# Graph attention network: one two-head layer, then three single-head layers

A Trainium2 kernel in raw Bass, and a series of changes to it. Each change is traced through the code, then its result is given.

Each attention layer walks units of up to 2304 edges (`CAP`) that end in one block of 125 nodes, with buffers such as `edges`, `rows_in`, `own`, `onehot` and `rescale` doubled by the parity `h`. GpSimd gathers source rows, ScalarE builds masks and applies `Exp`, VectorE takes maxima and forms logits and weighted rows, and TensorE transposes, expands node values to edges, sums rows per node and projects the result. The sums of one unit stay in `ps_acc` until `finish` in the next unit multiplies `acc` by the factor in `rescale[1 - h]` and adds them to it. `ps_acc` also holds the transposed maxima, and in the first layer `ps_out` is one bank shared by the transposed result, the projection and the edge scores. Counting semaphores order the engines, and `own_steps` makes VectorE wait for each of its own chained instructions.

## The inputs

The reference program's inputs, by name, type and shape:

~~~text
x: float32 [12500, 64]
src: int32 [212500]
dst: int32 [212500]
edge_attr_64: float32 [212500, 64]
L0_gnn_W: float32 [64, 128]
L0_gnn_attn_l: float32 [2, 64]
L0_gnn_attn_r: float32 [2, 64]
L0_gnn_bn_gamma: float32 [64]
L0_gnn_bn_beta: float32 [64]
L1_gnn_W1: float32 [64, 64]
L1_gnn_a1s: float32 [64]
L1_gnn_a1d: float32 [64]
L1_gnn_b1: float32 [64]
L1_gnn_W2: float32 [64, 64]
L1_gnn_a2s: float32 [64]
L1_gnn_a2d: float32 [64]
L1_gnn_b2: float32 [64]
L1_gnn_W3: float32 [64, 64]
L1_gnn_a3s: float32 [64]
L1_gnn_a3d: float32 [64]
L1_gnn_b3: float32 [64]
~~~

## The kernel

This version passes the check below. Parts that the changes do not touch are left out, as marked.

~~~python
from contextlib import ExitStack
import concourse.bass as bass
from concourse import mybir
F32 = mybir.dt.float32
I32 = mybir.dt.int32
BF16 = mybir.dt.bfloat16
ALU = mybir.AluOpType
ACT = mybir.ActivationFunctionType
AX = mybir.AxisListType
P = 128
D = 64
NB = 125
Q = 18
CAP = P * Q
GROUP = 4
BANK = 512
CHUNKS = -(-Q // GROUP)
SLOPE = 0.2
EPS = 1e-5
BIG = float(2 ** 80)
ROW = D + 2
def bcast(ap, axis, count):
    wide = ap.unsqueeze(axis)
    shape = list(wide.shape)
    shape[axis] = count
    return wide.to_broadcast(shape)
def chunk_cols(g):
    return range(g * GROUP, min((g + 1) * GROUP, Q))
class Constants:
    def __init__(self, nc, ctx):
        def sb(name, shape, dt=F32):
            return ctx.enter_context(nc.sbuf_tensor(name, shape, dt))
        self.ident = sb("ident", [P, P])
        self.ones = sb("ones", [P, P])
        self.iota_nodes = sb("iota_nodes", [P, NB])
        self.eps = sb("eps", [P, 1])
        self.last_unit = sb("last_unit", [1, 1], I32)
        self.nc = nc
        self.taken = []
    def sem(self, name):
        self.taken.append(self.nc.alloc_semaphore(name=name))
        return self.taken[-1]
    def end_phase(self):
        self.nc.clear_and_free_semaphores(self.taken)
        self.nc.all_engine_barrier()
        self.taken = []
def wait_apart(eng, sem, value, passed):
    eng.wait_ge(sem, value)
    eng.sem_inc(passed, 1)
def own_steps(eng, chain, base=0):
    count = {}
    def step(ins, signal=None):
        signal, before = (chain, base) if signal is None else (signal, 0)
        count[id(signal)] = count.get(id(signal), 0) + 1
        ins.then_inc(signal, 1)
        eng.wait_ge(signal, before + count[id(signal)])
    step.taken = lambda: count[id(chain)]
    return step
def list_units(nc, con, dst, unit_ints, unit_floats, n_nodes, n_edges):
# ... lines 60 to 65 left out
    with ExitStack() as ctx:
        def sb(name, shape, dt=F32):
            return ctx.enter_context(nc.sbuf_tensor(name, shape, dt))
        def ps(name):
            return ctx.enter_context(nc.psum_tensor(name, [P, BANK], F32))
# ... lines 71 to 113 left out
        MADE = 13
        with nc.Block() as block:
            @block.sync
            def _(sp):
                def rows_of(off):
                    return dst[off:off + n_edges].rearrange("(p j) -> p j", p=rows)
                sp.dma_start(dst_rows[:, :], rows_of(0)).then_inc(dst_loaded, 16)
                sp.dma_start(dst_next[:, :], rows_of(1)).then_inc(dst_loaded, 16)
                sp.wait_ge(list_made, 4)
                sp.dma_start(unit_ints.rearrange("(p c) k -> p c k", p=P), ints[:, :, :]).then_inc(stored, 16)
                sp.dma_start(unit_floats.rearrange("(p c) k -> p c k", p=P), floats[:, :, :]).then_inc(stored, 16)
                sp.wait_ge(stored, 32)
            @block.gpsimd
            def _(gp):
                def iota(out, pattern, base=0, channel=0):
                    gp.iota(out, pattern, base=base, channel_multiplier=channel,
                            allow_small_or_imprecise_dtypes=True).then_inc(const_made, 1)
                def where(out, compare, fill, base, n, column=-1):
                    gp.affine_select(out=out, in_=out, compare_op=compare, fill=fill, base=base,
                                     pattern=[[column, n]], channel_multiplier=-column
                                     ).then_inc(const_made, 1)
# ... lines 135 to 219 left out
def layer_norm_relu(e, step, con, x, out, square, small, nb, to_act, from_act):
    mean, var, rstd = small
    step(e.tensor_reduce(mean, x, AX.X, ALU.add))
    step(e.tensor_scalar(mean, mean, 1.0 / D, None, ALU.mult))
    step(e.tensor_tensor(out, x, bcast(mean, 2, D), ALU.subtract), to_act)
    e.wait_ge(from_act, 1)
    step(e.tensor_reduce(var, square, AX.X, ALU.add), to_act)
    e.wait_ge(from_act, 2)
    step(e.reciprocal(rstd, rstd))
    step(e.tensor_tensor(out, out, bcast(rstd, 2, D), ALU.mult), to_act)
def layer_norm_act(ac, con, out, final, square, small, to_act, from_act, seen):
    mean, var, rstd = small
    ac.wait_ge(to_act, seen + 1)
    ac.activation(square, out, ACT.Square).then_inc(from_act, 1)
    ac.wait_ge(to_act, seen + 2)
    ac.activation(rstd, var, ACT.Sqrt, bias=con.eps[0:NB, 0:1], scale=1.0 / D).then_inc(from_act, 1)
    ac.wait_ge(to_act, seen + 3)
    ac.activation(final, out, ACT.Relu).then_inc(from_act, 1)
# ... lines 238 to 273 left out
def first_nodes(nc, con, x, attn_l, attn_r, w, table, heads, n_nodes):
    nb = n_nodes // NB
    with ExitStack() as ctx:
        def sb(name, shape, dt=F32):
            return ctx.enter_context(nc.sbuf_tensor(name, shape, dt))
        def ps(name):
            return ctx.enter_context(nc.psum_tensor(name, [P, BANK], F32))
# ... lines 281 to 296 left out
            def _(sp):
                sp.dma_start(xs[:, :, :], x.rearrange("(p b) d -> p b d", p=NB)).then_inc(loaded, 16)
                sp.dma_start(ws[:, :], w).then_inc(w_loaded, 16)
                for k, a in enumerate((attn_l, attn_r)):
                    sp.dma_start(wp[:, k, :], a.rearrange("h d -> (h d)").partition_broadcast(D)
                                 ).then_inc(w_loaded, 16)
                sp.wait_ge(products_copied, groups)
                sp.dma_start(table.rearrange("(p b) d -> p b d", p=NB), rows_out[:, :, :]).then_inc(stored, 16)
                sp.wait_ge(stored, 16)
            @block.vector
            def _(ve):
                step = own_steps(ve, chain)
                ve.wait_ge(w_loaded, 48)
                step(ve.tensor_tensor(wp[:, :, :], wp[:, :, :], bcast(ws[:, :], 1, 2), ALU.mult))
                step(ve.tensor_reduce(wa[:, :], wp[:, :, :].rearrange("p k (h d) -> p (k h) d", h=heads), AX.X,
                                      ALU.add), wa_made)
                ve.wait_ge(loaded, 16)
                layer_norm_relu(ve, step, con, xs[:, :, :], hs[:, :, :], sq[:, :, :], small, nb, to_act, from_act)
            @block.scalar
            def _(ac):
                layer_norm_act(ac, con, hs[:, :, :], rows_out[:, :, 0:D], sq[:, :, :], small, to_act, from_act, 0)
                node_products_copy(ac, ps_t, ps_o, h_t, rows_out[:, :, D:], 2 * heads, nb, turned, turned_copied,
                                   multiplied, products_copied)
            @block.tensor
            def _(te):
                te.wait_ge(wa_made, 1)
                node_products_pe(te, con, rows_out, ps_t, ps_o, h_t, wa[:, :], 2 * heads, nb, from_act, 3, turned,
                                 turned_copied, multiplied, products_copied)
def extend_weights(nc, sb, name, w, a_src, a_dst):
    return sb(name + "_wx", [D, ROW]), sb(name + "_as", [D, D]), sb(name + "_ad", [D, D]), sb(name + "_wp", [D, D])
def load_extended(sp, ext, w, a_src, a_dst, loaded):
    wx, a_s, a_d, _ = ext
    sp.dma_start(wx[:, 0:D], w).then_inc(loaded, 16)
    sp.dma_start(a_s[:, :], a_src.partition_broadcast(D)).then_inc(loaded, 16)
    sp.dma_start(a_d[:, :], a_dst.partition_broadcast(D)).then_inc(loaded, 16)
def make_extended(ve, step, ext):
    wx, a_s, a_d, wp = ext
    for k, a in enumerate((a_s, a_d)):
        step(ve.tensor_tensor(wp[:, :], wx[:, 0:D], a[:, :], ALU.mult))
        step(ve.tensor_reduce(wx[:, D + k:D + k + 1], wp[:, :], AX.X, ALU.add))
def middle_nodes(nc, con, x, h0, gamma, beta, w, a_src, a_dst, x_mid, table, n_nodes):
    nb = n_nodes // NB
    with ExitStack() as ctx:
        def sb(name, shape, dt=F32):
            return ctx.enter_context(nc.sbuf_tensor(name, shape, dt))
        def ps(name):
            return ctx.enter_context(nc.psum_tensor(name, [P, BANK], F32))
# ... lines 344 to 361 left out
        def by_feature(t):
            return t[:, :, :].rearrange("p b d -> p d b")
# ... lines 364 to 396 left out
            def _(ac):
                ac.wait_ge(centred, 1)
                ac.activation(sq[:, :, :], hs[:, :, :], ACT.Square).then_inc(squared, 1)
                ac.wait_ge(summed, 2)
                ac.activation(root[:, :], ps_stat[0:NB, 0:D], ACT.Sqrt, bias=con.eps[0:NB, 0:1],
                              scale=1.0 / n_nodes).then_inc(rooted, 1)
                layer_norm_act(ac, con, hs[:, :, :], hs[:, :, :], sq[:, :, :], small, to_act, from_act, 0)
                node_products_copy(ac, ps_t, ps_o, h_t, rows_out, ROW, nb, turned, turned_copied,
                                   multiplied, products_copied)
            @block.tensor
            def _(te):
                for k in range(2):
                    te.wait_ge(part_made, k + 1)
                    te.matmul(ps_stat[0:NB, 0:D], con.ones[0:NB, 0:NB], part[:, :]).then_inc(summed, 1)
                te.wait_ge(w_made, 4)
                node_products_pe(te, con, hs, ps_t, ps_o, h_t, ext[0][:, :], ROW, nb, from_act, 3, turned,
                                 turned_copied, multiplied, products_copied)
def attention_layer(nc, con, name, units, src, dst, table, out, edge_attr=None, attn_l=None, w_out=None,
                    bias=None, residual=None, next_weights=None):
    unit_ints, unit_floats = units
    first = edge_attr is not None
    heads = 2 if first else 1
    row = D + 2 * heads
    part = D + 1
    vals = 2 * heads
    out_cols = D if (first or residual is not None) else ROW
    OUT_LAG = 3 if residual is None else 2
    PARTS = 3
    SCORE_AT = BANK // 2
    PROJ_AT = P
    MAX_AT = BANK // 2
    with ExitStack() as ctx:
        def sb(tag, shape, dt=F32):
            return ctx.enter_context(nc.sbuf_tensor(f"{name}_{tag}", shape, dt))
        def ps(tag):
            return ctx.enter_context(nc.psum_tensor(f"{name}_{tag}", [P, BANK], F32))
        def sem(tag):
            return con.sem(f"{name}_{tag}")
        def two(make, tag, *args):
            return [make(f"{tag}{k}", *args) for k in range(2)]
# ... lines 437 to 453 left out
        max_state = sb("max_state", [NB, heads])
        rescale = two(sb, "rescale", [NB, heads])
        node_vals = sb("node_vals", [NB, vals])
        rest = sb("rest", [NB, vals])
# ... lines 458 to 465 left out
        result_t = sb("result_t", [heads * D, NB])
        if first:
            edges = two(sb, "edges", [P, Q, D])
            pairs_t = sb("pairs_t", [P, Q // 2, P])
# ... lines 470 to 476 left out
        else:
            bias_sb = sb("bias_sb", [NB, D])
            self_row = sb("self_row", [NB, part])
            self_max = sb("self_max", [NB, 1])
            if residual is not None:
                res_sb = two(sb, "res_sb", [NB, D])
            else:
# ... lines 484 to 489 left out
        rows_taken = two(sem, "rows_taken")
        store_int_loaded, w_loaded, w_made, state_set = (
            sem("store_int_loaded"), sem("w_loaded"), sem("w_made"), sem("state_set"))
        chain = sem("chain")
        passed_sp, passed_gp, passed_te = sem("passed_sp"), sem("passed_gp"), sem("passed_te")
        local_made, onehot_built, turned, onehot_copied, mask_made = (
            sem("local_made"), sem("onehot_built"), sem("turned"), sem("onehot_copied"), sem("mask_made"))
        pairs_turned, pairs_copied, scored, scores_copied, scores_ready = (
            sem("pairs_turned"), sem("pairs_copied"), sem("scored"), sem("scores_copied"), sem("scores_ready"))
        masked_made, columns_maxed, maxima_turned = (
            sem("masked_made"), sem("columns_maxed"), sem("maxima_turned"))
        split_made, expanded, logits_made, weights_made = (
            sem("split_made"), sem("expanded"), sem("logits_made"), sem("weights_made"))
        rows_weighted, aggregated = sem("rows_weighted"), sem("aggregated")
        result_made, result_turned, result_copied, projected, out_made = (
            sem("result_made"), sem("result_turned"), sem("result_copied"), sem("projected"), sem("out_made"))
        def last_pair(eng):
            last = eng.value_load(con.last_unit[0:1, 0:1], min_val=0, max_val=unit_ints.shape[0] - 3)
            return eng.snap(last // 2)
        def unit_pairs(eng):
            return eng.snap(last_pair(eng) + 1)
        with nc.Block() as block:
            @block.sync
            def _(sp):
                last = last_pair(sp)
                pairs = sp.snap(last + 1)
                def node0_of(ints):
                    return sp.value_load(ints[0:1, 0:1], min_val=0, max_val=table.shape[0] - NB)
                def window(array, edge0):
                    return array[bass.ds(edge0, CAP)].rearrange("(p t) -> p t", p=P)
                def wait_used(sem, value, wait):
                    if wait:
                        wait_apart(sp, sem, value, passed_sp)
                def load_unit(u, h, k, wait):
# ... lines 524 to 532 left out
                    sp.dma_start(unit_par[h][:, :], unit_floats[bass.ds(u, 1), :].to_broadcast([P, 4])
                                 ).then_inc(meta_loaded[h], 16)
                    if first:
                        sp.dma_start(edges[h][:, :, :], edge_attr[bass.ds(edge0, CAP), :]
                                     .rearrange("(p t) d -> p t d", p=P)).then_inc(edges_loaded[h], 16)
                    sp.dma_start(own[h][:, :], table[bass.ds(node0, NB), :]).then_inc(own_loaded[h], 16)
                def load_residual(n, h):
                    if residual is not None:
                        node0 = node0_of(unit_int[h])
                        if not (isinstance(n, int) and n == 0):
                            wait_apart(sp, out_made, n, passed_sp)
                        sp.dma_start(res_sb[h][:, :], residual[bass.ds(node0, NB), :]
                                     ).then_inc(res_loaded[h], 16)
                def store(u, h, k):
                    sp.dma_start(store_int[:, :], unit_ints[bass.ds(u, 1), :]).then_inc(store_int_loaded, 16)
                    wait_apart(sp, store_int_loaded, 16 * u + 16, passed_sp)
                    node0 = node0_of(store_int)
                    wait_apart(sp, stored[1 - h], 16 * k + 32 + 16 * h, passed_sp)
                    wait_apart(sp, out_made, u + OUT_LAG, passed_sp)
                    sp.dma_start(out[bass.ds(node0, NB), :], out_sb[h][:, :]).then_inc(stored[h], 16)
                if first:
                    for half in range(2):
                        sp.dma_start(w_cols[half * D:(half + 1) * D, :], w_out).then_inc(w_loaded, 16)
# ... lines 556 to 563 left out
                for h in range(2):
                    sp.sem_inc(stored[h], 32)
                sp.sem_inc(res_loaded[1], 16)
                load_unit(0, 0, 0, False)
                load_unit(1, 1, 0, False)
# ... lines 569 to 579 left out
                for h in range(2):
                    wait_apart(sp, idx_loaded[h], 16 * pairs + 16, passed_sp)
                    wait_apart(sp, meta_loaded[h], 32 * pairs + 32, passed_sp)
                    wait_apart(sp, own_loaded[h], 16 * pairs + 16, passed_sp)
                    if first:
                        wait_apart(sp, edges_loaded[h], 16 * pairs + 16, passed_sp)
                    wait_apart(sp, stored[h], 16 * pairs + 32, passed_sp)
            @block.gpsimd
            def _(gp):
                pairs = unit_pairs(gp)
                with gp.Fori(0, pairs) as i:
                    for h in range(2):
                        gp.wait_ge(rows_taken[h], i + 1)
                        wait_apart(gp, idx_loaded[h], 16 * i + 16, passed_gp)
                        for t in range(Q):
                            gp.indirect_dma_start(rows_in[h][:, t, :], None, table[:, :],
                                                  bass.IndirectOffsetOnAxis(ap=idx[h][:, t:t + 1], axis=0)
                                                  ).then_inc(gathered[h], 16)
            @block.vector
            def _(ve):
                pairs = unit_pairs(ve)
                STEPS = 20 if first else 23
                ve.wait_ge(w_loaded, 5 * 16 if first else 4 * 16 if next_weights else 16)
                if first:
                    step = own_steps(ve, w_made)
                    step(ve.tensor_tensor(al[:, :], al[:, :], w_cols[:, :], ALU.mult))
                    step(ve.tensor_reduce(wl[:, :], al[:, :].rearrange("p (h d) -> p h d", h=heads), AX.X,
                                          ALU.add))
                    step(ve.memset(pair_w[:, :], 0.0))
                    step(ve.tensor_copy(pair_w[0:D, 0:heads], wl[0:D, :]))
                    step(ve.tensor_copy(pair_w[D:P, heads:2 * heads], wl[D:P, :]))
                elif next_weights:
                    make_extended(ve, own_steps(ve, w_made), ext)
                step = own_steps(ve, state_set)
                step(ve.memset(acc[:, :], 0.0))
                step(ve.memset(rescale[1][:, :], 0.0))
                step(ve.memset(max_state[:, :], 0.0))
                step(ve.memset(ps_acc[0:NB, 0:heads * part], 0.0))
                if residual is not None:
                    step(ve.memset(res_sb[1][:, :], 0.0))
                step(ve.memset(ps_out[:, :], 0.0))
                ve.sem_inc(result_turned, 1)
                def build_onehot(n, k, h):
                    ve.wait_ge(meta_loaded[h], 32 * k + 32)
                    ve.tensor_scalar(dst_local[:, :], dst_ids[h][:, :], unit_par[h][:, 0:1], None,
                                     ALU.subtract).then_inc(local_made, 1)
                    ve.wait_ge(local_made, n + 1)
                    ve.tensor_tensor(onehot[h][:, :, :], bcast(con.iota_nodes[:, :], 1, Q),
                                     bcast(dst_local[:, :], 2, NB), ALU.is_equal).then_inc(onehot_built, 1)
                def finish(i, h, n, step):
                    ve.wait_ge(weights_made, 2 * n + 2)
                    for hd in range(heads):
                        span = slice(hd * part, (hd + 1) * part)
                        step(ve.scalar_tensor_tensor(acc[:, span], acc[:, span], rescale[1 - h][:, hd:hd + 1],
                                                     ps_acc[0:NB, span], ALU.mult, ALU.add))
                    step(ve.tensor_scalar(inverse[:, :], acc[:, D::part], 1e-16, None, ALU.add))
                    step(ve.reciprocal(inverse[:, :], inverse[:, :]))
                    if first:
                        step(ve.tensor_scalar(result[:, 0:D], acc[:, 0:D], inverse[:, 0:1], None, ALU.mult))
                        ve.tensor_scalar(result[:, D:2 * D], acc[:, part:part + D], inverse[:, 1:2], None,
                                         ALU.mult).then_inc(result_made, 1)
                        return
                    ve.scalar_tensor_tensor(result[:, :], acc[:, 0:D], inverse[:, 0:1], bias_sb[:, :],
                                            ALU.mult, ALU.add).then_inc(result_made, 1)
                    if residual is not None:
                        ve.wait_ge(result_made, n + 1)
                        ve.wait_ge(res_loaded[1 - h], 16 * i + 16)
                        ve.wait_ge(stored[1 - h], 16 * i + 16 + 16 * h)
                        ve.tensor_tensor(out_sb[1 - h][:, :], result[:, :], res_sb[1 - h][:, :], ALU.add
                                         ).then_inc(out_made, 1)
                def begin(h, step):
                    carries, begins, low = (unit_par[h][0:NB, k:k + 1] for k in (1, 2, 3))
                    step(ve.tensor_copy(node_vals[:, 0:heads], own[h][:, D + heads:row]))
                    if first:
                        step(ve.tensor_scalar(max_before[:, :], max_state[:, :], carries, low, ALU.mult, ALU.add))
                        return
                    step(ve.tensor_tensor(self_max[:, :], own[h][:, D:D + 1], own[h][:, D + 1:D + 2], ALU.add))
                    step(ve.scalar_tensor_tensor(self_max[:, :], self_max[:, :], SLOPE, self_max[:, :],
                                                 ALU.mult, ALU.max))
                    step(ve.tensor_scalar(self_max[:, :], self_max[:, :], begins, None, ALU.mult))
                    step(ve.scalar_tensor_tensor(max_before[:, :], max_state[:, :], carries, self_max[:, :],
                                                 ALU.mult, ALU.add))
                def begin_sums(h, step):
                    carries, begins = (unit_par[h][0:NB, k:k + 1] for k in (1, 2))
                    ve.tensor_scalar(self_row[:, 0:D], own[h][:, 0:D], begins, None, ALU.mult)
                    step(ve.tensor_copy(self_row[:, D:part], begins))
                    step(ve.scalar_tensor_tensor(acc[:, :], acc[:, :], carries, self_row[:, :],
                                                 ALU.mult, ALU.add))
                def weigh(i, h, n, k_next, step):
                    ve.wait_ge(gathered[h], 16 * Q * i + 16 * Q)
                    ve.wait_ge(own_loaded[h], 16 * i + 16)
                    if first:
                        ve.wait_ge(scores_copied, n + 1)
                        ve.wait_ge(edges_loaded[h], 16 * i + 16)
                        ve.tensor_tensor(scores_sum[:, :, :], edge_scores[:, :, :], rows_in[h][:, :, D:D + heads],
                                         ALU.add).then_inc(scores_ready, 1)
                        ve.tensor_tensor(edges[h][:, :, :], edges[h][:, :, :], rows_in[h][:, :, 0:D], ALU.add
                                         ).then_inc(rows_taken[h], 1)
                    begin(h, step)
                    for hd in range(heads):
                        ve.wait_ge(masked_made, heads * n + hd + 1)
                        ve.tensor_reduce(column_max[:, hd, :], masked[:, hd, :, :].rearrange("p t n -> p n t"),
                                         AX.X, ALU.max).then_inc(columns_maxed, 1)
                    ve.wait_ge(maxima_turned, n + 1)
                    step(ve.tensor_reduce(max_src[:, :], ps_acc[0:NB, MAX_AT:MAX_AT + heads * P]
                                          .rearrange("p (h e) -> p h e", h=heads), AX.X, ALU.max))
                    step(ve.tensor_tensor(max_unit[:, :], node_vals[:, 0:heads], max_src[:, :], ALU.add))
                    step(ve.scalar_tensor_tensor(max_unit[:, :], max_unit[:, :], SLOPE, max_unit[:, :],
                                                 ALU.mult, ALU.max))
                    step(ve.tensor_tensor(node_vals[:, heads:vals], max_before[:, :], max_unit[:, :], ALU.max))
                    step(ve.tensor_copy(node_split[:, 0, :], node_vals[:, :]))
                    step(ve.tensor_tensor(rest[:, :], node_vals[:, :], node_split[:, 0, :], ALU.subtract))
                    step(ve.tensor_copy(node_split[:, 1, :], rest[:, :]))
                    ve.tensor_tensor(node_split[:, 2, :], rest[:, :], node_split[:, 1, :], ALU.subtract
                                     ).then_inc(split_made, 1)
                    step(ve.tensor_tensor(rescale[h][:, :], max_before[:, :], node_vals[:, heads:vals],
                                          ALU.subtract))
                    step(ve.tensor_copy(max_state[:, :], node_vals[:, heads:vals]))
                    ve.wait_ge(expanded, n + 1)
                    step(ve.tensor_reduce(edge_vals[:, :, :], ps_edge[:, 0:Q * PARTS * vals]
                                          .rearrange("p (t s k) -> p t k s", s=PARTS, k=vals), AX.X, ALU.add))
                    scores = scores_sum[:, :, :] if first else rows_in[h][:, :, D:D + 1]
                    step(ve.tensor_tensor(logits[:, :, :], scores, edge_vals[:, :, 0:heads], ALU.add))
                    step(ve.scalar_tensor_tensor(logits[:, :, :], logits[:, :, :], SLOPE, logits[:, :, :],
                                                 ALU.mult, ALU.max))
                    step(ve.tensor_tensor(logits[:, :, :], logits[:, :, :], edge_vals[:, :, heads:vals],
                                          ALU.subtract))
                    ve.tensor_scalar(logits[:, :, :], logits[:, :, :], 0.0, None, ALU.min).then_inc(logits_made, 1)
                    ve.wait_ge(aggregated, n + 1)
                    build_onehot(n + 1, k_next, 1 - h)
                    finish(i, h, n, step)
                    if not first:
                        begin_sums(h, step)
                    ve.wait_ge(weights_made, 2 * n + 3)
                    rows = edges[h] if first else rows_in[h]
                    for hd in range(heads):
                        ins = ve.tensor_tensor(weighted[:, :, hd * part:hd * part + D], rows[:, :, 0:D],
                                               bcast(weights[:, :, hd], 2, D), ALU.mult)
                    if not first:
                        ins.then_inc(rows_taken[h], 1)
                    ve.tensor_copy(weighted[:, :, D::part], weights[:, :, :]).then_inc(rows_weighted, 1)
                for h in range(2):
                    ve.sem_inc(rows_taken[h], 1)
                build_onehot(0, 0, 0)
                with ve.Fori(0, pairs) as i:
                    for h in range(2):
                        n = ve.snap(2 * i + h)
                        step = own_steps(ve, chain, ve.snap(n * STEPS))
                        weigh(i, h, n, i + h, step)
                        assert step.taken() == STEPS, step.taken()
                n = ve.snap(2 * pairs)
                ve.wait_ge(aggregated, n + 1)
                finish(pairs, 0, n, own_steps(ve, chain, ve.snap(n * STEPS)))
            @block.scalar
            def _(ac):
                pairs = unit_pairs(ac)
                def copy_pairs(n):
                    ac.wait_ge(pairs_turned, n + 1)
                    for j0 in range(0, Q // 2, GROUP):
                        j1 = min(j0 + GROUP, Q // 2)
                        ins = ac.activation(
                            pairs_t[:, j0:j1, :],
                            ps_big[j0 // GROUP][:, 0:(j1 - j0) * P].rearrange("p (j e) -> p j e", e=P),
                            ACT.Copy)
                    ins.then_inc(pairs_copied, 1)
                def copy_scores(n):
                    ac.wait_ge(scored, n + 1)
                    ac.activation(edge_scores[:, :, :], ps_out[:, SCORE_AT:SCORE_AT + Q * heads]
                                  .rearrange("p (t k) -> p t k", k=heads), ACT.Copy
                                  ).then_inc(scores_copied, 1)
                def make_mask(n, h):
                    ac.wait_ge(onehot_built, n + 1)
                    ac.activation(mask[:, :, :], onehot[h][:, :, :], ACT.Copy, bias=-BIG, scale=BIG
                                  ).then_inc(mask_made, 1)
                def copy_result(n):
                    if residual is None:
                        ac.wait_ge(result_turned, n + 1)
                        ac.activation(result_t[:, :], ps_out[0:heads * D, 0:NB], ACT.Copy if first else ACT.Relu
                                      ).then_inc(result_copied, 1)
                def copy_out(i, h, n):
                    if residual is None:
                        ac.wait_ge(projected, n + 1)
                        ac.wait_ge(stored[h], 16 * i + 16)
                        ac.activation(out_sb[h][:, :], ps_out[0:NB, PROJ_AT:PROJ_AT + out_cols], ACT.Copy,
                                      scale=1.0 / heads).then_inc(out_made, 1)
                ac.sem_inc(weights_made, 2)
                if first:
                    copy_pairs(0)
                    copy_scores(0)
                make_mask(0, 0)
                with ac.Fori(0, pairs) as i:
                    for h in range(2):
                        n = ac.snap(2 * i + h)
                        ac.wait_ge(mask_made, n + 1)
                        if first:
                            ac.wait_ge(scores_ready, n + 1)
                        else:
                            ac.wait_ge(gathered[h], 16 * Q * i + 16 * Q)
                        for hd in range(heads):
                            for t in range(Q):
                                score = scores_sum[:, t, hd:hd + 1] if first else rows_in[h][:, t, D:D + 1]
                                ins = ac.activation(masked[:, hd, t, :], mask[:, t, :], ACT.Identity, bias=score)
                            ins.then_inc(masked_made, 1)
                        ac.wait_ge(turned, n + 1)
                        for g in range(CHUNKS):
                            cols = len(chunk_cols(g)) * P
                            ins = ac.activation(onehot_t[:, g * BANK:g * BANK + cols], ps_big[g][0:NB, 0:cols],
                                                ACT.Copy)
                        ins.then_inc(onehot_copied, 1)
                        copy_result(n)
                        if first:
                            copy_pairs(n + 1)
                        ac.wait_ge(logits_made, n + 1)
                        ac.activation(weights[:, :, :], logits[:, :, :], ACT.Exp).then_inc(weights_made, 1)
                        ac.activation(rescale[h][:, :], rescale[h][:, :], ACT.Exp).then_inc(weights_made, 1)
                        if first:
                            ac.wait_ge(scored, n + 2)
                        copy_out(i, h, n)
                        if first:
                            copy_scores(n + 1)
                        make_mask(n + 1, 1 - h)
                for h in range(2):
                    n = ac.snap(2 * pairs + h)
                    copy_result(n)
                    copy_out(pairs, h, n)
            @block.tensor
            def _(te):
                pairs = unit_pairs(te)
                def turn_pairs(n, k, h):
                    te.wait_ge(edges_loaded[h], 16 * k + 16)
                    for j in range(Q // 2):
                        ins = te.transpose(ps_big[j // GROUP][:, j % GROUP * P:(j % GROUP + 1) * P],
                                           edges[h][:, 2 * j:2 * j + 2, :].rearrange("p t d -> p (t d)"),
                                           con.ident[:, :])
                    ins.then_inc(pairs_turned, 1)
                def score_pairs(n):
                    te.wait_ge(pairs_copied, n + 1)
                    for j in range(Q // 2):
                        at = SCORE_AT + 2 * heads * j
                        ins = te.matmul(ps_out[:, at:at + 2 * heads], pairs_t[:, j, :], pair_w[:, :])
                    ins.then_inc(scored, 1)
                def turn_onehot(n, h):
                    te.wait_ge(onehot_built, n + 1)
                    for t in range(Q):
                        ins = te.transpose(ps_big[t // GROUP][0:NB, t % GROUP * P:(t % GROUP + 1) * P],
                                           onehot[h][:, t, :], con.ident[:, :])
                    ins.then_inc(turned, 1)
                def project(n):
                    if residual is None:
                        te.wait_ge(result_copied, n + 1)
                        te.matmul(ps_out[0:NB, PROJ_AT:PROJ_AT + out_cols], result_t[:, :],
                                  w_heads[:, :] if first else ext[0][:, :]).then_inc(projected, 1)
                def turn_result(n):
                    if residual is None:
                        te.wait_ge(out_made, n + 1)
                        wait_apart(te, result_made, n + 1, passed_te)
                        te.transpose(ps_out[0:heads * D, 0:NB], result[:, :], con.ident[0:NB, 0:NB]
                                     ).then_inc(result_turned, 1)
                te.sem_inc(aggregated, 1)
                te.wait_ge(result_turned, 1)
                if first:
                    te.wait_ge(w_made, 5)
                    turn_pairs(0, 0, 0)
                    score_pairs(0)
                elif next_weights:
                    te.wait_ge(w_made, 4)
                turn_onehot(0, 0)
                with te.Fori(0, pairs) as i:
                    for h in range(2):
                        n = te.snap(2 * i + h)
                        te.wait_ge(columns_maxed, heads * n + heads)
                        for hd in range(heads):
                            ins = te.transpose(ps_acc[0:NB, MAX_AT + hd * P:MAX_AT + (hd + 1) * P],
                                               column_max[:, hd, :], con.ident[:, :])
                        ins.then_inc(maxima_turned, 1)
                        te.wait_ge(onehot_copied, n + 1)
                        if first:
                            turn_pairs(n + 1, i + h, 1 - h)
                        te.wait_ge(split_made, n + 1)
                        for t in range(Q):
                            ins = te.matmul(ps_edge[:, PARTS * vals * t:PARTS * vals * (t + 1)],
                                            onehot_t[:, t * P:(t + 1) * P],
                                            node_split[:, :, :].rearrange("p s k -> p (s k)"))
                        ins.then_inc(expanded, 1)
                        project(n)
                        if first:
                            score_pairs(n + 1)
                        turn_onehot(n + 1, 1 - h)
                        if first:
                            te.wait_ge(scores_copied, n + 2)
                        turn_result(n)
                        te.wait_ge(rows_weighted, n + 1)
                        for t in range(Q):
                            ins = te.matmul(ps_acc[0:NB, 0:heads * part], onehot[h][:, t, :], weighted[:, t, :],
                                            start=t == 0, stop=t == Q - 1)
                        ins.then_inc(aggregated, 1)
                n = te.snap(2 * pairs)
                project(n)
                turn_result(n)
                project(te.snap(n + 1))
def graph_network(nc, n_nodes, n_edges, x, src, dst, edge_attr, w0, attn_l, attn_r, gamma, beta, w1, a1s,
                  a1d, b1, w2, a2s, a2d, b2, w3, a3s, a3d, b3, out):
    blocks = n_nodes // NB
    rounds = -(-n_edges // CAP)
    grid = -(-(blocks * rounds + 2) // P) * P
    def dram(name, shape, dt=F32):
        return nc.dram_tensor(name, shape, dt).ap()
    unit_ints, unit_floats = dram("unit_ints", (grid, 2), I32), dram("unit_floats", (grid, 4))
    h_in = dram("h_in", (n_nodes, D + 4))
    h_heads, x_mid = dram("h_heads", (n_nodes, D)), dram("x_mid", (n_nodes, D))
    tables = [dram(f"table{k}", (n_nodes, ROW)) for k in range(3)]
    units = unit_ints, unit_floats
    with ExitStack() as ctx:
        con = Constants(nc, ctx)
        list_units(nc, con, dst, unit_ints, unit_floats, n_nodes, n_edges)
        con.end_phase()
        first_nodes(nc, con, x, attn_l, attn_r, w0, h_in, 2, n_nodes)
        con.end_phase()
        attention_layer(nc, con, "heads", units, src, dst, h_in, h_heads,
                        edge_attr=edge_attr, attn_l=attn_l, w_out=w0)
        con.end_phase()
        middle_nodes(nc, con, x, h_heads, gamma, beta, w1, a1s, a1d, x_mid, tables[0], n_nodes)
        plain = [(b1, (w2, a2s, a2d)), (b2, (w3, a3s, a3d)), (b3, None)]
        for k, (bias, following) in enumerate(plain):
            con.end_phase()
            attention_layer(nc, con, f"plain{k}", units, src, dst, tables[k],
                            tables[k + 1] if following else out, bias=bias, next_weights=following,
                            residual=None if following else x_mid)
NAMES = ["x", "src", "dst", "edge_attr_64", "L0_gnn_W", "L0_gnn_attn_l", "L0_gnn_attn_r", "L0_gnn_bn_gamma",
         "L0_gnn_bn_beta", "L1_gnn_W1", "L1_gnn_a1s", "L1_gnn_a1d", "L1_gnn_b1", "L1_gnn_W2", "L1_gnn_a2s",
         "L1_gnn_a2d", "L1_gnn_b2", "L1_gnn_W3", "L1_gnn_a3s", "L1_gnn_a3d", "L1_gnn_b3"]
def kernel(**inputs):
    import numpy as np
    import concourse.bacc as bacc
    from concourse.bass_utils import run_bass_kernel_spmd
    arrays = {name: np.ascontiguousarray(inputs[name]) for name in NAMES}
    n_nodes, n_edges = arrays["x"].shape[0], arrays["src"].shape[0]
    for name, fill in (("src", 0), ("dst", 2 * n_nodes), ("edge_attr_64", 0)):
        a = arrays[name]
        arrays[name] = np.concatenate([a, np.full((CAP,) + a.shape[1:], fill, a.dtype)])
    nc = bacc.Bacc("TRN2", target_bir_lowering=False, num_devices=1)
    args = [nc.dram_tensor("in_" + name, arrays[name].shape, mybir.dt.from_np(arrays[name].dtype),
                           kind="ExternalInput").ap() for name in NAMES]
    out = nc.dram_tensor("out", (n_nodes, D), F32, kind="ExternalOutput").ap()
    graph_network(nc, n_nodes, n_edges, *args, out)
    r = run_bass_kernel_spmd(nc, [{"in_" + name: arrays[name] for name in NAMES}], core_ids=[0])
    return r.results[0]["out"]
~~~

## The check

Each version is built for the chip and then run in the instruction-level simulator with its race detector on. The run must end, and the outputs must be finite and agree with the reference within bounds. A version can fail by a data race (a PSUM bank conflict among them), a semaphore race, a deadlock, NaN or inf, wrong values, a read of memory that it has not written, or a refusal by the build. The simulator fills memory that was never written with NaN and refuses most reads of bytes that still belong to an earlier tile.

## Change 1, to the kernel above

~~~diff
--- before.py
+++ after.py
@@ -676,6 +676,11 @@
                         ve.tensor_tensor(edges[h][:, :, :], edges[h][:, :, :], rows_in[h][:, :, 0:D], ALU.add
                                          ).then_inc(rows_taken[h], 1)
                     begin(h, step)
+                    ve.wait_ge(aggregated, n + 1)
+                    build_onehot(n + 1, k_next, 1 - h)
+                    finish(i, h, n, step)
+                    if not first:
+                        begin_sums(h, step)
                     for hd in range(heads):
                         ve.wait_ge(masked_made, heads * n + hd + 1)
                         ve.tensor_reduce(column_max[:, hd, :], masked[:, hd, :, :].rearrange("p t n -> p n t"),
@@ -705,11 +710,6 @@
                     step(ve.tensor_tensor(logits[:, :, :], logits[:, :, :], edge_vals[:, :, heads:vals],
                                           ALU.subtract))
                     ve.tensor_scalar(logits[:, :, :], logits[:, :, :], 0.0, None, ALU.min).then_inc(logits_made, 1)
-                    ve.wait_ge(aggregated, n + 1)
-                    build_onehot(n + 1, k_next, 1 - h)
-                    finish(i, h, n, step)
-                    if not first:
-                        begin_sums(h, step)
                     ve.wait_ge(weights_made, 2 * n + 3)
                     rows = edges[h] if first else rows_in[h]
                     for hd in range(heads):
@@ -762,7 +762,9 @@
                         ac.wait_ge(stored[h], 16 * i + 16)
                         ac.activation(out_sb[h][:, :], ps_out[0:NB, PROJ_AT:PROJ_AT + out_cols], ACT.Copy,
                                       scale=1.0 / heads).then_inc(out_made, 1)
-                ac.sem_inc(weights_made, 2)
+                ac.sem_inc(weights_made, 1)
+                ac.wait_ge(state_set, 2)
+                ac.activation(rescale[1][:, :], rescale[1][:, :], ACT.Exp).then_inc(weights_made, 1)
                 if first:
                     copy_pairs(0)
                     copy_scores(0)
@@ -789,6 +791,9 @@
                         copy_result(n)
                         if first:
                             copy_pairs(n + 1)
+                        if not first:
+                            ac.wait_ge(masked_made, n + 1)
+                            make_mask(n + 1, 1 - h)
                         ac.wait_ge(logits_made, n + 1)
                         ac.activation(weights[:, :, :], logits[:, :, :], ACT.Exp).then_inc(weights_made, 1)
                         ac.activation(rescale[h][:, :], rescale[h][:, :], ACT.Exp).then_inc(weights_made, 1)
@@ -797,7 +802,7 @@
                         copy_out(i, h, n)
                         if first:
                             copy_scores(n + 1)
-                        make_mask(n + 1, 1 - h)
+                            make_mask(n + 1, 1 - h)
                 for h in range(2):
                     n = ac.snap(2 * pairs + h)
                     copy_result(n)
@@ -847,14 +852,16 @@
                 with te.Fori(0, pairs) as i:
                     for h in range(2):
                         n = te.snap(2 * i + h)
+                        te.wait_ge(onehot_copied, n + 1)
+                        if first:
+                            turn_pairs(n + 1, i + h, 1 - h)
                         te.wait_ge(columns_maxed, heads * n + heads)
                         for hd in range(heads):
                             ins = te.transpose(ps_acc[0:NB, MAX_AT + hd * P:MAX_AT + (hd + 1) * P],
                                                column_max[:, hd, :], con.ident[:, :])
                         ins.then_inc(maxima_turned, 1)
-                        te.wait_ge(onehot_copied, n + 1)
                         if first:
-                            turn_pairs(n + 1, i + h, 1 - h)
+                            score_pairs(n + 1)
                         te.wait_ge(split_made, n + 1)
                         for t in range(Q):
                             ins = te.matmul(ps_edge[:, PARTS * vals * t:PARTS * vals * (t + 1)],
@@ -862,8 +869,6 @@
                                             node_split[:, :, :].rearrange("p s k -> p (s k)"))
                         ins.then_inc(expanded, 1)
                         project(n)
-                        if first:
-                            score_pairs(n + 1)
                         turn_onehot(n + 1, 1 - h)
                         if first:
                             te.wait_ge(scores_copied, n + 2)
~~~

The change moves `build_onehot`, `finish` and `begin_sums` ahead of the column maxima, applies `Exp` to the initial `rescale[1]`, makes the plain layers' mask earlier, and issues `turn_pairs` and `score_pairs` sooner. Two things are to be checked: whether `finish` has read `ps_acc` before the maxima transposes write that bank, and whether `copy_result(n)` has read `ps_out` before `score_pairs(n + 1)` writes it.

`finish(i, h, n, step)` reads `ps_acc[0:NB, span]` once per head, each time inside `step`, which adds an increment and then runs `eng.wait_ge(signal, before + count[id(signal)])`. VectorE passes those waits only when the reads have completed, and only afterwards issues the reductions that increment `columns_maxed`, `heads` times per unit. TensorE's transposes into `MAX_AT` stand behind `te.wait_ge(columns_maxed, heads * n + heads)`. The reads therefore come first.

On ScalarE, `copy_result(n)` reads `ps_out` and `copy_pairs(n + 1)` follows it, its last activation raising `pairs_copied` to `n` + 2. `score_pairs(n + 1)` starts by waiting for exactly that count. The Trainium skill, page "PSUM — Partial Sum Buffer", states that ScalarE's queue is strict FIFO, so the count covers the read by `copy_result(n)`. The moved `turn_pairs` waits for loaded edges and for `onehot_copied`, which ScalarE raises before `copy_result(n)`, so no circle forms. `copy_out` still waits for `scored` at `n` + 2 and for `projected` at `n` + 1, which covers both earlier writers of the bank.

Verdict: it passes the check.

Result: the version passed the check.

## Change 2, on top of change 1

~~~diff
--- before.py
+++ after.py
@@ -678,8 +678,8 @@
                     begin(h, step)
                     ve.wait_ge(aggregated, n + 1)
                     build_onehot(n + 1, k_next, 1 - h)
-                    finish(i, h, n, step)
                     if not first:
+                        finish(i, h, n, step)
                         begin_sums(h, step)
                     for hd in range(heads):
                         ve.wait_ge(masked_made, heads * n + hd + 1)
@@ -700,6 +700,8 @@
                     step(ve.tensor_tensor(rescale[h][:, :], max_before[:, :], node_vals[:, heads:vals],
                                           ALU.subtract))
                     step(ve.tensor_copy(max_state[:, :], node_vals[:, heads:vals]))
+                    if first:
+                        finish(i, h, n, step)
                     ve.wait_ge(expanded, n + 1)
                     step(ve.tensor_reduce(edge_vals[:, :, :], ps_edge[:, 0:Q * PARTS * vals]
                                           .rearrange("p (t s k) -> p t k s", s=PARTS, k=vals), AX.X, ALU.add))
@@ -762,9 +764,7 @@
                         ac.wait_ge(stored[h], 16 * i + 16)
                         ac.activation(out_sb[h][:, :], ps_out[0:NB, PROJ_AT:PROJ_AT + out_cols], ACT.Copy,
                                       scale=1.0 / heads).then_inc(out_made, 1)
-                ac.sem_inc(weights_made, 1)
-                ac.wait_ge(state_set, 2)
-                ac.activation(rescale[1][:, :], rescale[1][:, :], ACT.Exp).then_inc(weights_made, 1)
+                ac.sem_inc(weights_made, 2)
                 if first:
                     copy_pairs(0)
                     copy_scores(0)
@@ -798,11 +798,11 @@
                         ac.activation(weights[:, :, :], logits[:, :, :], ACT.Exp).then_inc(weights_made, 1)
                         ac.activation(rescale[h][:, :], rescale[h][:, :], ACT.Exp).then_inc(weights_made, 1)
                         if first:
+                            make_mask(n + 1, 1 - h)
                             ac.wait_ge(scored, n + 2)
                         copy_out(i, h, n)
                         if first:
                             copy_scores(n + 1)
-                            make_mask(n + 1, 1 - h)
                 for h in range(2):
                     n = ac.snap(2 * pairs + h)
                     copy_result(n)
@@ -860,8 +860,6 @@
                             ins = te.transpose(ps_acc[0:NB, MAX_AT + hd * P:MAX_AT + (hd + 1) * P],
                                                column_max[:, hd, :], con.ident[:, :])
                         ins.then_inc(maxima_turned, 1)
-                        if first:
-                            score_pairs(n + 1)
                         te.wait_ge(split_made, n + 1)
                         for t in range(Q):
                             ins = te.matmul(ps_edge[:, PARTS * vals * t:PARTS * vals * (t + 1)],
@@ -869,6 +867,8 @@
                                             node_split[:, :, :].rearrange("p s k -> p (s k)"))
                         ins.then_inc(expanded, 1)
                         project(n)
+                        if first:
+                            score_pairs(n + 1)
                         turn_onehot(n + 1, 1 - h)
                         if first:
                             te.wait_ge(scores_copied, n + 2)
~~~

The change moves the first layer's `finish` after the `max_state` copy, its `make_mask` before `copy_out` and `score_pairs` after `project`, and replaces the initial `Exp` with a count of two. Two things are to be checked: whether `copy_out` reads `ps_out` only after `score_pairs(n + 1)` has finished writing it, and whether `finish` at `n` = 0 reads a `rescale[1]` that is already set.

`score_pairs(n + 1)` issues nine matmuls into `ps_out`, and the last one raises `scored`. `score_pairs(0)` brings the count to 1, so this call brings it to `n` + 2. ScalarE runs `ac.wait_ge(scored, n + 2)` directly before `copy_out(i, h, n)`, and matmuls complete in program order, so both the projection and the scores are written by then. TensorE's next work is `turn_onehot`, which writes `ps_big`; it next writes `ps_out` in `turn_result(n)`, behind `scores_copied` at `n` + 2 and `out_made` at `n` + 1. On the other side, `project(n)` waits for `result_copied`, so the scores that follow it cannot meet `copy_result(n)`.

At `n` = 0 and `h` = 0 `finish` reads `rescale[1]`. VectorE itself wrote it with `step(ve.memset(rescale[1][:, :], 0.0))`, which waits for `state_set` to reach 2. The wait `2 * n + 2` is met by `ac.sem_inc(weights_made, 2)`, and ScalarE first writes `rescale[1]` in unit 1. `acc` and `ps_acc` hold zeros, so the factor 0 leaves `acc` at zero.

Verdict: it passes the check.

Result: the version passed the check.

## Change 3, on top of change 1

~~~diff
--- before.py
+++ after.py
@@ -797,8 +797,6 @@
                         ac.wait_ge(logits_made, n + 1)
                         ac.activation(weights[:, :, :], logits[:, :, :], ACT.Exp).then_inc(weights_made, 1)
                         ac.activation(rescale[h][:, :], rescale[h][:, :], ACT.Exp).then_inc(weights_made, 1)
-                        if first:
-                            ac.wait_ge(scored, n + 2)
                         copy_out(i, h, n)
                         if first:
                             copy_scores(n + 1)
~~~

The change removes the ScalarE wait on `scored` that stood before `copy_out` in the first layer. Two things are to be checked: whether `projected` reaching `n + 1` implies that `score_pairs(n + 1)` has finished writing the `ps_out` bank that `copy_out` reads, and whether `copy_scores(n + 1)` still reads its scores only after they are complete.

In this order TensorE issues `score_pairs(n + 1)` right after the maxima transposes, then the 18 expanding matmuls, then `project(n)`. The increment of `projected` is attached to the matmul in `project(n)` and brings the count to `n` + 1, once per unit. The Trainium skill, page "TensorE: Matmul & The Clock Gate", states that matmuls start and complete in program order. `ac.wait_ge(projected, n + 1)` inside `copy_out` therefore covers all nine score matmuls as well as the projection. After `project(n)` TensorE writes `ps_big` in `turn_onehot`, and its next write to `ps_out`, in `turn_result(n)`, stands behind `te.wait_ge(scores_copied, n + 2)` and `out_made` at `n` + 1. Nothing writes the bank while `copy_out` reads it.

`copy_scores(n + 1)` carries its own wait: `ac.wait_ge(scored, n + 1)` with the argument `n + 1` asks for `n` + 2. The last matmul of `score_pairs(n + 1)` raises `scored` to that value. The removed line repeated this condition, so the scores are complete when they are copied.

Verdict: it passes the check.

Result: the version passed the check.

## Change 4, on top of change 3

~~~diff
--- before.py
+++ after.py
@@ -678,8 +678,8 @@
                     begin(h, step)
                     ve.wait_ge(aggregated, n + 1)
                     build_onehot(n + 1, k_next, 1 - h)
-                    finish(i, h, n, step)
                     if not first:
+                        finish(i, h, n, step)
                         begin_sums(h, step)
                     for hd in range(heads):
                         ve.wait_ge(masked_made, heads * n + hd + 1)
@@ -700,6 +700,8 @@
                     step(ve.tensor_tensor(rescale[h][:, :], max_before[:, :], node_vals[:, heads:vals],
                                           ALU.subtract))
                     step(ve.tensor_copy(max_state[:, :], node_vals[:, heads:vals]))
+                    if first:
+                        finish(i, h, n, step)
                     ve.wait_ge(expanded, n + 1)
                     step(ve.tensor_reduce(edge_vals[:, :, :], ps_edge[:, 0:Q * PARTS * vals]
                                           .rearrange("p (t s k) -> p t k s", s=PARTS, k=vals), AX.X, ALU.add))
@@ -858,8 +860,6 @@
                             ins = te.transpose(ps_acc[0:NB, MAX_AT + hd * P:MAX_AT + (hd + 1) * P],
                                                column_max[:, hd, :], con.ident[:, :])
                         ins.then_inc(maxima_turned, 1)
-                        if first:
-                            score_pairs(n + 1)
                         te.wait_ge(split_made, n + 1)
                         for t in range(Q):
                             ins = te.matmul(ps_edge[:, PARTS * vals * t:PARTS * vals * (t + 1)],
@@ -867,6 +867,8 @@
                                             node_split[:, :, :].rearrange("p s k -> p (s k)"))
                         ins.then_inc(expanded, 1)
                         project(n)
+                        if first:
+                            score_pairs(n + 1)
                         turn_onehot(n + 1, 1 - h)
                         if first:
                             te.wait_ge(scores_copied, n + 2)
~~~

The change moves the first layer's `finish` after the `max_state` copy and issues `score_pairs(n + 1)` after `project(n)` instead of before the wait on `split_made`. Two things are to be checked: whether `copy_out` and `score_pairs(n + 1)` are kept from accessing the `ps_out` bank at once, and whether `finish` reads the `ps_acc` sums before the next aggregating matmuls overwrite them.

`copy_out` in unit `n` reads `ps_out` columns 128 to 191 on 125 partitions after `ac.wait_ge(projected, n + 1)` and a wait on `stored[h]`. The increment of `projected` belongs to the matmul in `project(n)`. `score_pairs(n + 1)` now stands behind that matmul and writes columns 256 to 291 of the same bank on 128 partitions. Its only wait, `pairs_copied` at `n` + 2, is met by `copy_pairs(n + 1)`, which ScalarE issued before its wait for `logits_made`. Once `project(n)` completes, TensorE may run the nine score matmuls while ScalarE runs `copy_out`. ScalarE asks for `scored` only later, inside `copy_scores(n + 1)`, so no semaphore separates the read from these writes.

`finish` reads `ps_acc` inside `step`, before VectorE increments `rows_weighted`, and the aggregating matmuls wait for `rows_weighted` at `n` + 1, so the sums are safe.

The columns in `ps_out` are disjoint, but the Trainium skill, page "PSUM — Partial Sum Buffer", states that two engines in one bank and quadrant collide at any address and that a colliding read returns wrong data.

Verdict: it fails with a data race.

Result: the version failed with a data race.

~~~text
PsumBankConflict: PSUM bank conflict (core 0): Activation READ(heads_ps_out) and the earlier PE WRITE(heads_ps_out) both use PSUM bank 7, partitions 0-31, and nothing orders them: the earlier instruction is PE instruction #353 and engine Activation is only synchronized with PE instructions through #344. Two engines may not access one 2048-byte PSUM bank within the same 32-partition quadrant at the same time, reads included and whether or not their bytes overlap (here partitions 0-127 on PE and 0-124 on Activation): the bank is one single-ported RAM per partition and the hardware does not arbitrate. On trn2 the NEFF runs to completion and NRT reports TRAINIUM_NC_ERROR_TYPE_PSUM_COLLISION (NRT_EXEC_COMPLETED_WITH_ERR, code 1004), a colliding read can return corrupted data and a colliding Activation or DVE write is mostly dropped; measured for every pairing of a PE write, an Activation read or write and a DVE read or write in one block, clean across quadrants and across banks. Order the two with a semaphore wait, or put them on different banks. (neuron-cc's scheduler fences such pairs, in a pass concourse does not run; Tile serializes the accesses to each PSUM bank.)
[cut]
~~~

## Change 5, to the kernel above

~~~diff
--- before.py
+++ after.py
@@ -676,6 +676,11 @@
                         ve.tensor_tensor(edges[h][:, :, :], edges[h][:, :, :], rows_in[h][:, :, 0:D], ALU.add
                                          ).then_inc(rows_taken[h], 1)
                     begin(h, step)
+                    ve.wait_ge(aggregated, n + 1)
+                    build_onehot(n + 1, k_next, 1 - h)
+                    finish(i, h, n, step)
+                    if not first:
+                        begin_sums(h, step)
                     for hd in range(heads):
                         ve.wait_ge(masked_made, heads * n + hd + 1)
                         ve.tensor_reduce(column_max[:, hd, :], masked[:, hd, :, :].rearrange("p t n -> p n t"),
@@ -705,11 +710,6 @@
                     step(ve.tensor_tensor(logits[:, :, :], logits[:, :, :], edge_vals[:, :, heads:vals],
                                           ALU.subtract))
                     ve.tensor_scalar(logits[:, :, :], logits[:, :, :], 0.0, None, ALU.min).then_inc(logits_made, 1)
-                    ve.wait_ge(aggregated, n + 1)
-                    build_onehot(n + 1, k_next, 1 - h)
-                    finish(i, h, n, step)
-                    if not first:
-                        begin_sums(h, step)
                     ve.wait_ge(weights_made, 2 * n + 3)
                     rows = edges[h] if first else rows_in[h]
                     for hd in range(heads):
@@ -762,7 +762,9 @@
                         ac.wait_ge(stored[h], 16 * i + 16)
                         ac.activation(out_sb[h][:, :], ps_out[0:NB, PROJ_AT:PROJ_AT + out_cols], ACT.Copy,
                                       scale=1.0 / heads).then_inc(out_made, 1)
-                ac.sem_inc(weights_made, 2)
+                ac.sem_inc(weights_made, 1)
+                ac.wait_ge(state_set, 2)
+                ac.activation(rescale[1][:, :], rescale[1][:, :], ACT.Exp).then_inc(weights_made, 1)
                 if first:
                     copy_pairs(0)
                     copy_scores(0)
@@ -789,6 +791,8 @@
                         copy_result(n)
                         if first:
                             copy_pairs(n + 1)
+                        ac.wait_ge(masked_made, heads * n + heads)
+                        make_mask(n + 1, 1 - h)
                         ac.wait_ge(logits_made, n + 1)
                         ac.activation(weights[:, :, :], logits[:, :, :], ACT.Exp).then_inc(weights_made, 1)
                         ac.activation(rescale[h][:, :], rescale[h][:, :], ACT.Exp).then_inc(weights_made, 1)
@@ -797,7 +801,6 @@
                         copy_out(i, h, n)
                         if first:
                             copy_scores(n + 1)
-                        make_mask(n + 1, 1 - h)
                 for h in range(2):
                     n = ac.snap(2 * pairs + h)
                     copy_result(n)
~~~

The change moves `build_onehot`, `finish` and `begin_sums` ahead of the column maxima, applies `Exp` to the initial `rescale[1]`, and makes the next mask before the `logits_made` wait in every layer. Two things are to be checked: whether `masked` is rewritten only after both heads' `tensor_reduce` have read it, and whether `finish` has read `ps_acc` before the maxima transposes write that bank.

`masked` is written by ScalarE at the top of a unit and read by one `tensor_reduce` per head, each incrementing `columns_maxed`. TensorE waits for `heads * n + heads` of these before it raises `maxima_turned`; VectorE waits for `maxima_turned` at `n` + 1 before the chain that ends in `logits_made`. ScalarE still runs `ac.wait_ge(logits_made, n + 1)` before it reaches the next unit's writes, so both reductions have finished. `mask`, not `masked`, is rewritten sooner. Its readers are the 18 activations per head, the last of each head raising `masked_made`, and `ac.wait_ge(masked_made, heads * n + heads)` waits for the full count of unit `n`. `make_mask(n + 1, 1 - h)` needs `onehot_built` at `n` + 2, which VectorE now raises before the maxima.

`finish` reads `ps_acc` in instructions wrapped in `step`, so VectorE waits for each to complete. The reductions that increment `columns_maxed` are issued after those waits, and the transposes into `MAX_AT` need `heads * n + heads` increments. The sums are read before TensorE writes that bank.

Verdict: it passes the check.

Result: the version passed the check.

## Change 6, on top of change 2

~~~diff
--- before.py
+++ after.py
@@ -764,7 +764,9 @@
                         ac.wait_ge(stored[h], 16 * i + 16)
                         ac.activation(out_sb[h][:, :], ps_out[0:NB, PROJ_AT:PROJ_AT + out_cols], ACT.Copy,
                                       scale=1.0 / heads).then_inc(out_made, 1)
-                ac.sem_inc(weights_made, 2)
+                ac.sem_inc(weights_made, 1)
+                ac.wait_ge(state_set, 2)
+                ac.activation(rescale[1][:, :], rescale[1][:, :], ACT.Exp).then_inc(weights_made, 1)
                 if first:
                     copy_pairs(0)
                     copy_scores(0)
~~~

The change replaces ScalarE's initial `weights_made` count of two with a count of one, a wait for `state_set` to reach 2, and an `Exp` on `rescale[1]` that adds the other. Two things are to be checked: whether that `Exp` falls between the memset of `rescale[1]` and its read by `finish` at `n` = 0, and whether `acc` is correct with the new starting factor.

VectorE's setup runs `own_steps(ve, state_set)`: the memset of `acc` makes the count 1 and the memset of `rescale[1]` makes it 2. ScalarE's `ac.wait_ge(state_set, 2)` therefore places the `Exp` after that memset has completed. Before these memsets VectorE waits only for loaded weights and its own steps, never for ScalarE, so the wait is always met. `ac.sem_inc(weights_made, 1)` gives one count and the completed `Exp` the second. `finish` at `n` = 0 waits for `2 * n + 2` = 2, and ScalarE's next increments of `weights_made` come in unit 0, after this `Exp` in its strict FIFO queue. The read of `rescale[1 - h]` with `h` = 0 thus follows the `Exp`, and VectorE next writes `rescale[1]` in unit 1.

The factor becomes exp(0), about 1, in place of 0. In `finish` it multiplies `acc`, which the setup zeroed, and adds `ps_acc[0:NB, span]`, also zeroed by `step(ve.memset(ps_acc[0:NB, 0:heads * part], 0.0))`. Zero times any finite factor plus zero is zero, so `acc` starts with the same value.

Verdict: it passes the check.

Result: the version passed the check.
